# A change to a kernel

A Trainium2 kernel in Tile for eight cores. Each change is traced through the code before it is run; then its result is given, and at the end why.

## The inputs

From the reference program:

~~~python
kernel_name = 'mk_adj_resnorm_d1_adj_r2_fb550d'
_drawn_inputs = setup_float32
def setup_float32(seed: int=0):
    np.random.seed(seed)
    _w = jnp.asarray
    def _rec_inputs():
        import jax
        import jax.numpy as jnp
        _gk = jax.random.key(0)
        x = 7.22e-05 + 1 * jax.random.normal(jax.random.fold_in(_gk, 1), (2048, 512), jnp.float32)
        _w = (1.0 + jnp.arange(2048, dtype=jnp.float32)) ** (-0.5)
        _w = _w / _w.mean()
        _pij = jnp.clip(0.000976562 * _w[:, None] * _w[None, :], 0.0, 1.0)
        _a = jax.random.uniform(jax.random.fold_in(_gk, 2), (2048, 2048)) < _pij
        _a = jnp.logical_or(_a, jnp.swapaxes(_a, -1, -2))
        _a = jnp.logical_or(_a, jnp.eye(2048, dtype=bool))
        _af = _a.astype(jnp.float32)
        _d = jnp.maximum(_af.sum(-1), 1.0) ** (-0.5)
        _af = _af * _d[..., :, None] * _d[..., None, :]
        adj = _af
        return (x, adj)
    x, adj = _rec_inputs()
    def _L0_gnn_setup():
        import jax, jax.numpy as jnp
        import numpy as np
        N = 4096
        D = 512
        def adjacent_mat(adj):
            adj = adj + jnp.eye(adj.shape[0], dtype=adj.dtype)
            deg = jnp.sum(adj, axis=1)
            dinv = jnp.where(deg > 0, deg ** (-0.5), 0.0).astype(adj.dtype)
            return dinv[:, None] * adj * dinv[None, :]
        key = jax.random.key(0)
        k1, k2 = jax.random.split(key)
        x = jax.random.normal(k1, (N, D), dtype=jnp.float32)
        Coefficient2 = 1e-08 * jnp.ones((N, N), dtype=jnp.float32)
        A = jax.random.uniform(k2, (N, N), dtype=jnp.float32)
        return {'x': x, 'Coefficient2': Coefficient2, 'A': A}
    _L0_gnn_all = _L0_gnn_setup()
    _L0_gnn_in = {k: v for k, v in _L0_gnn_all.items() if k in ()}
    del _L0_gnn_all
    return {'x': x, 'adj': adj}
def setup_float32(seed=0):
    import zlib
    import numpy as np
    out = dict(_drawn_inputs(seed))
    spreads = {}
    factors = {}
    for name, (base, spread) in spreads.items():
        noise = np.random.default_rng([zlib.crc32(name.encode()), seed]).standard_normal(out[name].shape)
        drawn = base * np.exp(spread * noise) if base else spread * noise
        out[name] = jnp.asarray(drawn.astype(out[name].dtype))
    for name, factor in factors.items():
        out[name] = (out[name] * factor).astype(out[name].dtype)
    return out
def setup_inputs():
    return {k: jnp.asarray(v).astype(jnp.bfloat16) for k, v in setup_float32(0).items()}
~~~

## The kernel

This version passes the check below.

~~~python
import concourse.bass as bass
import concourse.tile as tile
from concourse import libnrt, mybir
from concourse.masks import make_identity
BF = mybir.dt.bfloat16
F32 = mybir.dt.float32
ALU = mybir.AluOpType
ACTF = mybir.ActivationFunctionType
AX = mybir.AxisListType
ET = mybir.EngineType
N, D, R, P, M = 2048, 512, 256, 128, 2
H = D // 2
G = [list(range(8))]
SYNC = mybir.DependencyInfo(mybir.DependencyClass.Sync, mybir.DependencyReason.DATA)
def input_shard_spec():
    return {"adj": (("core_a", "core_b", "hbm"), None)}
def kernel(tc, ins, outs):
    nc = tc.nc
    x, adj, out = ins["x"], ins["adj"], outs[0]
    with (
        tc.sbuf_pool(name="sbuf", bufs=1) as sb,
        tc.psum_pool(name="pst", bufs=4) as pst,
        tc.psum_pool(name="ps", bufs=1) as ps,
    ):
        T = lambda shape, dt, name: sb.tile(shape, dt, name=name)
        xp = [[T([P, 8, H], BF, f"x{h}{m}") for m in range(M)] for h in range(2)]
        ar = [T([P, N], BF, f"ar{m}") for m in range(M)]
        ac = [T([P, 8, R], BF, f"ac{m}") for m in range(M)]
        at = [T([P, 8, R], BF, f"at{m}") for m in range(M)]
        s = [T([P, 8, R], BF, f"s{m}") for m in range(M)]
        sd = [[T([P, R], BF, f"sd{m}{r}") for r in range(8)] for m in range(M)]
        NP = 26
        part = T([P, NP], F32, "part")
        pall = T([P, 8, NP], F32, "pall")
        w = [[T([P, H], BF, f"w{m}{h}") for h in range(2)] for m in range(M)]
        wall = [[T([P, 8, H], BF, f"wall{m}{h}") for h in range(2)] for m in range(M)]
        oa = T([P, D], BF, "oa")
        oalla = T([P, 8, D], BF, "oalla")
        ob = T([P, D], BF, "ob")
        oallb = T([P, 8, D], BF, "oallb")
        xv = x[:, :].rearrange("(r m p) d -> m p r d", p=P, m=M)
        shared = [pall[:]] + [a[:] for a in ac] + [wall[m][h][:] for m in range(M) for h in range(2)]
        shared += [oalla[:]] + [oallb[:]]
        with (
            tc.collective(replica_groups=G, shared_outs=shared, sems=15) as cc,
            tc.manual_schedule(engines={ET.PE, ET.DVE, ET.Activation, ET.SP, ET.Pool}),
        ):
            def gather(dst, src, i):
                inc = cc.remote_dma_broadcast_einops(dst, src, remote_sem=cc.sems[i], repeat="R p f -> S p R f")
                cc.wait_inc(cc.sems[i], inc, acquire=[dst])
            def swap(m):
                inc = cc.remote_dma_broadcast_einops(
                    ac[m][:],
                    ar[m][:].rearrange("p (s f) -> p s f", s=8),
                    remote_sem=cc.sems[5 + m],
                    rearrange="R p S f -> S p R f",
                )
                trig = cc.triggers[-1]
                cc.wait_inc(cc.sems[5 + m], inc, acquire=[ac[m][:]])
                return trig
            def loadx(h, m, r0, r1):
                return nc.sync.dma_start(out=xp[h][m][:, r0:r1, :], in_=xv[m][:, r0:r1, h * H : (h + 1) * H])
            def after(inst, dep):
                tc.add_manual_dep(inst.ins, dep.ins.name, SYNC, reason="order of the DMA queue")
            PIECES = [(0, 0, 1024), (0, 1024, 2048), (1, 0, 1024), (1, 1024, 1536), (1, 1536, 2048)]
            for m, c0, c1 in PIECES:
                nc.sync.dma_start(out=ar[m][:, c0:c1], in_=adj[m * P : (m + 1) * P, c0:c1])
            dz = T([P, 512], BF, "dz")
            nc.vector.memset(dz[:], 0.0)
            ones = T([P, 1], BF, "ones")
            nc.vector.memset(ones[:], 1.0)
            eps = T([P, 1], F32, "eps")
            nc.vector.memset(eps[:], 1e-5)
            warm = T([P, 1], F32, "warm")
            nc.scalar.activation(warm[:], eps[:], ACTF.Sqrt)
            ident = T([P, P], BF, "ident")
            make_identity(nc, ident[:])
            z = [[None, None], [None, None]]
            z[0] = [ps.tile([P, 512], F32, name=f"z0{m}", tag=f"z0{m}") for m in range(M)]
            dps = ps.tile([P, 512], F32, name="dps", tag="dps")
            def dummy(n, cols=512):
                for _ in range(n):
                    nc.tensor.matmul(dps[:, 0:cols], dz[:, 0:P], dz[:, 0:cols], start=True, stop=True)
            cp = ps.tile([P, M, 16], F32, name="cp", tag="cp")
            junk = T([P, 1024], BF, "junk")
            pts = [[pst.tile([P, 4, R], BF, name="pt", tag="pt") for hf in range(2)] for m in range(M)]
            def colsum(m, k0, k1):
                for k in range(k0, k1):
                    nc.tensor.matmul(
                        cp[:, m, k : k + 1], ar[m][:, k * P : (k + 1) * P], ones[:], start=True, stop=True
                    )
            def transp(m, k0, k1, par):
                for k in range(k0, k1):
                    if k % 2 in par:
                        nc.tensor.transpose(
                            pts[k % 2][k // 8][:, k // 2 % 4, m * P : (m + 1) * P],
                            ar[m][:, k * P : (k + 1) * P],
                            ident[:],
                        )
            def rowsum(m, c0, mid, c1, j):
                i = min(j, 1)
                if c1 > mid:
                    nc.scalar.activation(
                        junk[:, 0 : c1 - mid], ar[m][:, mid:c1], ACTF.Copy, accum_out=part[:, 19 + 5 * m + i : 20 + 5 * m + i]
                    )
                half = (mid - c0) // 2
                jv = T([P, half], F32, f"jv{m}{j}")
                return nc.vector.scalar_tensor_tensor(
                    jv[:],
                    ar[m][:, c0 : c0 + half],
                    0.0,
                    ar[m][:, c0 + half : mid],
                    ALU.add,
                    ALU.add,
                    accum_out=part[:, 16 + 5 * m + j : 17 + 5 * m + j],
                )
            nc.vector.memset(part[:], 0.0)
            pid_a = nc.scalar.partition_id()
            pid_p = nc.gpsimd.partition_id()
            colsum(0, 0, 8)
            transp(0, 0, 8, (0, 1))
            rowsum(0, 0, 512, 1024, 0)
            colsum(0, 8, 16)
            transp(0, 8, 16, (0, 1))
            rowsum(0, 1024, 1536, 2048, 1)
            g0 = nc.vector.tensor_copy(part[:, 0:16], cp[:, 0, :])
            colsum(1, 0, 8)
            rowsum(1, 0, 640, 1024, 0)
            colsum(1, 8, 12)
            g1 = rowsum(1, 1024, 1536, 1536, 1)
            colsum(1, 12, 16)
            rowsum(1, 1536, 1920, 2048, 2)
            nc.vector.tensor_tensor(part[:, 0:16], part[:, 0:16], cp[:, 1, :], ALU.add)
            transp(1, 0, 16, (0,))
            transp(1, 0, 16, (1,))
            swap(0)
            gather(pall[:], part[:], 0)
            after(loadx(0, 0, 0, 2), g0)
            after(loadx(0, 0, 2, 8), g1)
            dummy(2)
            cpd = ps.tile([P, 512], F32, name="cpd", tag="cp")
            nc.tensor.matmul(cpd[:], dz[:, 0:P], dz[:], start=True, stop=True)
            def add(m, r0, r1):
                q = slice(r0, r1)
                a = pts[m][0][:, q, :] if r1 <= 4 else at[m][:, q, :]
                eng = nc.gpsimd if (m, r0) in ((0, 6), (1, 4)) else nc.vector
                return eng.tensor_tensor(s[m][:, q, :], a, ac[m][:, q, :], ALU.add)
            def copy_at(m, r0, r1):
                nc.scalar.copy(at[m][:, r0:r1, :], pts[m][r0 // 4][:, r0 % 4 : r0 % 4 + r1 - r0, :])
            ga = add(0, 0, 4)
            after(swap(1), ga)
            for q in [(0, 1, 0, 2), (0, 1, 2, 5), (0, 1, 5, 8), (1, 0, 0, 4), (1, 0, 4, 8), (1, 1, 0, 4), (1, 1, 4, 8)]:
                l = loadx(*q)
                if q == (0, 1, 0, 2):
                    after(l, ga)
            copy_at(0, 4, 8)
            add(0, 6, 8)
            csum = T([P, 16], F32, "csum")
            rsum = T([P, 8, M], F32, "rsum")
            deg = T([P, 16], F32, "deg")
            msk = T([P, 16], mybir.dt.uint32, "msk")
            sq = T([P, 16], F32, "sq")
            dinv = T([P, 8, M], F32, "dinv")
            nc.vector.memset(dinv[:], 0.0)
            nc.vector.reduce_sum(csum[:], pall[:, :, 0:16].rearrange("p r k -> p k r"), AX.X)
            nc.vector.reduce_sum(rsum[:], pall[:, :, 16:26].rearrange("p r (m c) -> p r m c", m=M), AX.X)
            nc.vector.scalar_tensor_tensor(
                deg[:], csum[:], 2.0, rsum[:].rearrange("p r m -> p (r m)"), ALU.add, ALU.add
            )
            nc.scalar.activation(sq[:], deg[:], ACTF.Sqrt)
            nc.vector.tensor_single_scalar(msk[:], deg[:], 0.0, ALU.is_gt)
            add(0, 4, 5)
            nc.vector.reciprocal(sq[:], sq[:])
            nc.vector.copy_predicated(dinv[:].rearrange("p r m -> p (r m)"), msk[:], sq[:])
            copy_at(1, 4, 8)
            dmy = T([P, M], F32, "dmy")
            c2 = T([P, M], F32, "c2")
            V, A = nc.vector, nc.scalar
            nc.gpsimd.tensor_copy(dmy[:], dinv[:, bass.ds(pid_p, 1), :].rearrange("p o m -> p (o m)"))
            nc.gpsimd.tensor_tensor(c2[:], dmy[:], dmy[:], ALU.mult)
            nc.gpsimd.tensor_scalar_mul(c2[:], c2[:], 2.0)
            add(1, 4, 6)
            v = [[T([P, H], F32, f"v{m}{h}") for h in range(2)] for m in range(M)]
            def own(m, h):
                nc.gpsimd.tensor_scalar_mul(
                    v[m][h][:], xp[h][m][:, bass.ds(pid_p, 1), :].rearrange("p o f -> p (o f)"), c2[:, m : m + 1]
                )
            def scale(eng, m, r):
                d = dinv[:, r, m : m + 1]
                if eng is nc.scalar:
                    nc.scalar.mul(sd[m][r][:], s[m][:, r, :], d)
                else:
                    nc.vector.tensor_scalar_mul(sd[m][r][:], s[m][:, r, :], d)
            scale(V, 0, 0)
            scale(V, 0, 1)
            scale(A, 0, 2)
            scale(V, 0, 3)
            scale(A, 0, 4)
            add(0, 5, 6)
            scale(V, 0, 5)
            scale(A, 0, 6)
            add(1, 0, 2)
            scale(V, 0, 7)
            scale(V, 1, 0)
            scale(A, 1, 1)
            add(1, 2, 4)
            scale(V, 1, 2)
            scale(A, 1, 3)
            scale(V, 1, 4)
            scale(A, 1, 5)
            add(1, 6, 8)
            scale(V, 1, 6)
            scale(A, 1, 7)
            copy_at(0, 0, 4)
            copy_at(1, 0, 4)
            own(0, 0)
            own(1, 0)
            def mm1(z, m, h, mm, r0):
                for r in range(r0, r0 + 4):
                    nc.tensor.matmul(
                        z[:, 0:H],
                        sd[mm][r][:, m * P : (m + 1) * P],
                        xp[h][mm][:, r, :],
                        start=(mm == 0 and r == 0),
                        stop=(mm == 1 and r == 7),
                    )
            def evac(z, m, h):
                nc.vector.scalar_tensor_tensor(
                    w[m][h][:], z[:, 0:H], dmy[:, m : m + 1], v[m][h][:], ALU.mult, ALU.add
                )
                gather(wall[m][h][:], w[m][h][:], 1 + 2 * h + m)
            for mm in range(M):
                for r in range(8):
                    for m in range(M):
                        nc.tensor.matmul(
                            z[0][m][:, 0:H],
                            sd[mm][r][:, m * P : (m + 1) * P],
                            xp[0][mm][:, r, :],
                            start=(mm == 0 and r == 0),
                            stop=(mm == 1 and r == 7),
                        )
            for m in range(M):
                evac(z[0][m], m, 0)
            for m in range(M):
                own(m, 1)
            z[1] = [pst.tile([P, 512], F32, name=f"z1{m}", tag="pt") for m in range(M)]
            for m, i in ((0, 0), (1, 0), (0, 1), (1, 1), (0, 2), (0, 3), (1, 2), (1, 3)):
                mm1(z[1][m], m, 1, i // 2, i % 2 * 4)
                if i == 3:
                    evac(z[1][m], m, 1)
            xown = lambda h, m: xp[h][m][:, bass.ds(pid_a, 1), :].rearrange("p o f -> p (o f)")
            ya = [dps[:, 0:H], cpd[:, 0:H]]
            yb = [ps.tile([P, H], F32, name=f"yb{b}", tag=f"z0{b}") for b in range(2)]
            KS = [(mm, r) for mm in range(M) for r in range(8)]
            def finish(st, tag, meanwhile=lambda mv: None):
                mv = T([P, 2], F32, f"mv{tag}")
                sd_ = T([P, 1], F32, f"std{tag}")
                rs = T([P, 1], F32, f"rs{tag}")
                nc.vector.bn_aggr(mv[:], st[:])
                nc.scalar.activation(sd_[:], mv[:, 1:2], ACTF.Sqrt, bias=eps[:])
                meanwhile(mv)
                nc.vector.reciprocal(rs[:], sd_[:])
                return mv, rs
            for h in range(2):
                nc.scalar.copy(ya[h], xown(h, 0))
            for b in range(2):
                for h in range(2):
                    nc.scalar.copy(yb[b][h * 64 : h * 64 + 64, :], xown(h, 1)[b * 64 : b * 64 + 64, :])
            def tile_b(b, ks):
                for i in ks:
                    mm, r = KS[i]
                    for h in range(2):
                        nc.tensor.matmul(
                            yb[b][h * 64 : h * 64 + 64, :],
                            at[mm][:, r, P + b * 64 : P + b * 64 + 64],
                            wall[mm][h][:, r, :],
                            start=False,
                            stop=(i == 15),
                            skip_group_check=True,
                            tile_position=(0, 64 * h),
                        )
            EARLY = 1
            sta = T([P, 2, 6], F32, "sta")
            for h in range(2):
                for i, (mm, r) in enumerate(KS):
                    if (h, i) == (1, 8):
                        tile_b(0, range(EARLY))
                    nc.tensor.matmul(
                        ya[h],
                        at[mm][:, r, 0:P],
                        wall[mm][h][:, r, :],
                        start=False,
                        stop=(i == 15),
                        skip_group_check=True,
                    )
                nc.vector.bn_stats(sta[:, h, :], ya[h])
            yca = T([P, H], F32, "yca")
            mv, rs = finish(
                sta, "a", lambda mv: nc.vector.tensor_scalar(yca[:], ya[0], mv[:, 0:1], None, ALU.subtract)
            )
            nc.scalar.mul(oa[:, 0:H], yca[:], rs[:])
            nc.vector.tensor_scalar(oa[:, H:D], ya[1], mv[:, 0:1], rs[:], ALU.subtract, ALU.mult)
            nc.scalar.dma_start(out=out[0:P, :], in_=oa[:])
            for b in range(2):
                c = b * 64
                tile_b(b, range(0 if b else EARLY, 16))
                stb = T([P, 2, 6], F32, f"stb{b}")
                nc.vector.bn_stats(stb[:, 0, :], yb[b][:])
                nc.vector.tensor_copy(stb[0:64, 1, :], stb[64:128, 0, :])
                nc.vector.tensor_copy(stb[64:128, 1, :], stb[0:64, 0, :])
                yc = T([P, H], F32, f"yc{b}")
                mv, rs = finish(
                    stb,
                    f"b{b}",
                    lambda mv: nc.vector.tensor_scalar(
                        yc[64:128, :], yb[b][64:128, :], mv[64:128, 0:1], None, ALU.subtract
                    ),
                )
                nc.scalar.mul(ob[c : c + 64, H:D], yc[64:128, :], rs[64:128, :])
                nc.vector.tensor_scalar(
                    ob[c : c + 64, 0:H], yb[b][0:64, :], mv[0:64, 0:1], rs[0:64, :], ALU.subtract, ALU.mult
                )
            ov = out[:, :].rearrange("(r q) d -> q r d", r=8)
            steps = []
            for h in range(2):
                q = slice(h * H, (h + 1) * H)
                steps.append((ov[0:P, :, q], oalla[:, :, q], oa[:, q]))
            for b in range(2):
                q = slice(b * 64, b * 64 + 64)
                steps.append((ov[P + b * 64 : P + b * 64 + 64], oallb[q], ob[q]))
            for arm in tc.SwitchCoreId([ET.Pool, ET.SP]):
                base = arm.logical - arm.logical % 8
                ph = lambda r: libnrt.logical_to_physical_core_id(base + r, arm.node_id_4)
                mask = lambda r: libnrt.get_dma_mask_from_physical(ph(r), ph(0))
                near = [r for r in range(1, 8) if bin(mask(r)).count("1") == 16]
                far = [r for r in range(1, 8) if r not in near]
                dst = libnrt.PhysicalAddress.from_phys(ph(0), arm.node_id_4)
                r = arm.logical - base
                for i, (_, every, own) in enumerate(steps if r else []):
                    cc.remote_dma(
                        every[:, r, :],
                        own,
                        remote_sem=cc.sems[7 + 2 * i + (r in far)],
                        pid=dst.pnc,
                        routing_id=dst.rid,
                        dma_engine_mask=mask(r),
                    )
                if r == 0:
                    for i, (view, every, own) in enumerate(steps):
                        if i == 3:
                            nc.sync.dma_start(out=out[P:R, :], in_=ob[:])
                        for g, grp in enumerate((near, far)):
                            total = sum(bin(mask(r)).count("1") for r in grp)
                            cc.wait_inc(cc.sems[7 + 2 * i + g], total, acquire=[every[:, r, :] for r in grp])
                            todo = list(grp)
                            while todo:
                                r0 = r1 = todo.pop(0)
                                while todo and todo[0] == r1 + 1:
                                    r1 = todo.pop(0)
                                nc.sync.dma_start(out=view[:, r0 : r1 + 1, :], in_=every[:, r0 : r1 + 1, :])
~~~

## The check

Each version is built for the chip and then run in the instruction-level simulator with its race detector on. The run must end, and the outputs must be finite and agree with the reference within bounds. A version can fail by a data race, a semaphore race, a deadlock, NaN or inf, wrong values, a read of memory that it has not written, or a refusal by the build. The simulator fills memory that was never written with NaN and refuses most reads of bytes that still belong to an earlier tile. Tile gives a tile its slot at its first write; tiles of one tag take their slots in the order in which the code first writes them, while other ready work may be reordered; a deadlock over slots is found when the kernel is built.

## Change 1, to the kernel above

~~~diff
--- before.py
+++ after.py
@@ -42,7 +42,7 @@
         shared = [pall[:]] + [a[:] for a in ac] + [wall[m][h][:] for m in range(M) for h in range(2)]
         shared += [oalla[:]] + [oallb[:]]
         with (
-            tc.collective(replica_groups=G, shared_outs=shared, sems=15) as cc,
+            tc.collective(replica_groups=G, shared_outs=shared, sems=8) as cc,
             tc.manual_schedule(engines={ET.PE, ET.DVE, ET.Activation, ET.SP, ET.Pool}),
         ):
             def gather(dst, src, i):
@@ -135,8 +135,8 @@
             transp(1, 0, 16, (1,))
             swap(0)
             gather(pall[:], part[:], 0)
-            after(loadx(0, 0, 0, 2), g0)
-            after(loadx(0, 0, 2, 8), g1)
+            after(loadx(0, 0, 0, 3), g0)
+            after(loadx(0, 0, 3, 8), g1)
             dummy(2)
             cpd = ps.tile([P, 512], F32, name="cpd", tag="cp")
             nc.tensor.matmul(cpd[:], dz[:, 0:P], dz[:], start=True, stop=True)
@@ -197,13 +197,13 @@
             scale(V, 0, 3)
             scale(A, 0, 4)
             add(0, 5, 6)
+            scale(V, 0, 7)
             scale(V, 0, 5)
             scale(A, 0, 6)
             add(1, 0, 2)
-            scale(V, 0, 7)
+            add(1, 2, 4)
             scale(V, 1, 0)
             scale(A, 1, 1)
-            add(1, 2, 4)
             scale(V, 1, 2)
             scale(A, 1, 3)
             scale(V, 1, 4)
@@ -321,6 +321,7 @@
                     ob[c : c + 64, 0:H], yb[b][0:64, :], mv[0:64, 0:1], rs[0:64, :], ALU.subtract, ALU.mult
                 )
             ov = out[:, :].rearrange("(r q) d -> q r d", r=8)
+            SEM = [0, 1, 2, 3, 4, 5, 6, 7]
             steps = []
             for h in range(2):
                 q = slice(h * H, (h + 1) * H)
@@ -340,7 +341,7 @@
                     cc.remote_dma(
                         every[:, r, :],
                         own,
-                        remote_sem=cc.sems[7 + 2 * i + (r in far)],
+                        remote_sem=cc.sems[SEM[2 * i + (r in far)]],
                         pid=dst.pnc,
                         routing_id=dst.rid,
                         dma_engine_mask=mask(r),
@@ -351,7 +352,7 @@
                             nc.sync.dma_start(out=out[P:R, :], in_=ob[:])
                         for g, grp in enumerate((near, far)):
                             total = sum(bin(mask(r)).count("1") for r in grp)
-                            cc.wait_inc(cc.sems[7 + 2 * i + g], total, acquire=[every[:, r, :] for r in grp])
+                            cc.wait_inc(cc.sems[SEM[2 * i + g]], total, acquire=[every[:, r, :] for r in grp])
                             todo = list(grp)
                             while todo:
                                 r0 = r1 = todo.pop(0)
~~~

### Trace

1. Hunks in order.
 - `sems=15` becomes `sems=8`.
 - The two loads of `xp[0][0]` split at r = 3 instead of 2.
 - `scale(V, 0, 7)` moves ahead of `scale(V, 0, 5)`, and `add(1, 2, 4)` moves ahead of `scale(V, 1, 0)`. They touch `sd`, `s[1]`, `pts[1][0]` and `ac[1]`.
 - `SEM = [0, ..., 7]` is new.
 - The output sends and core 0's output waits use `cc.sems[SEM[2 * i + ...]]` in place of index 7 + 2i + far.

2. Does every index fit eight semaphores? `gather(pall[:], part[:], 0)` uses 0. `gather(wall[m][h][:], w[m][h][:], 1 + 2 * h + m)` uses 1, 2, 3, 4 for (h,m) = (0,0), (0,1), (1,0), (1,1). `cc.sems[5 + m]` uses 5 and 6. The output steps use i=0: 0, 1; i=1: 2, 3; i=2: 4, 5; i=3: 6, 7. The largest is 7, so indexing closes. Before the change the outputs used 7 to 14, disjoint from 0 to 6; now only 7 is unshared.

3. Load split. The two loads write r 0..2 and 3..7 of `xp[0][0]`, covering all eight rows once, and matmuls read r by r under the same tile. The `after` edges still point at `g0` and `g1`, both written earlier. `add(0, 0, 4)` touches no `xp`. Coverage is complete.

4. Scale order. `scale(V, 0, 7)` reads `s[0][:, 7, :]`, which `add(0, 6, 8)` writes earlier on GpSimd, and `dinv`, written by `copy_predicated`. Both writers precede it. `scale(V, 0, 5)` still follows `add(0, 5, 6)`.

5. `add(1, 2, 4)` has r1 = 4, so it reads `pts[1][0][:, 2:4, :]` on VectorE: one PSUM and one SBUF input, which is legal. Its producers, `transp(1, 0, 16, (1,))` and `swap(1)`, come earlier in the code, and `scale(V, 1, 2)` and `scale(A, 1, 3)` still come later. `swap(1)` waits only on `ga`, which does not depend on the moved lines, so no cycle appears.

6. Reuse of semaphore 0: can an output increment reach core 0 before its wait for `pall`? Sender r's `oa` needs `wall` from every core, core 0 included. Core 0's `w` comes from `z` times `dmy`, with `sd` scaled by `dinv`, and `dinv` comes from `pall`. So core 0 has passed that wait before any sender can finish `oa`. Semaphores 5 and 6 close likewise: `ac` feeds `s`, `sd` and `z`, hence core 0's `w`.

7. Reuse of semaphore 4: it counts arrivals of `wall[1][1]` and then step i=2, near group, the `ob[0:64]` sends. Take near sender r and another core q. Sender r needs its own copies of all `wall` pieces to finish `ob`. That shows that q's broadcast landed at r, not that it landed at core 0. Core 0's piece of `wall[1][1]` is sent once core 0's `w[1][1]` exists, and that value reads no gathered `wall`. After this gather core 0 sends nothing more: `steps if r else []` is empty for r = 0. Nothing that r awaits can therefore follow core 0's wait on semaphore 4.

8. Concretely, q's write to core 0 is late, while r has all eight pieces, finishes block 0 and issues its remote DMA into core 0 with `remote_sem=cc.sems[4]`. Its 16 increments (near means a mask of 16 bits) can stand in for q's missing ones. Core 0's wait for `wall[1][1]` can then pass with q's slice not landed. The Trainium skill's DMA page describes this arithmetic: when DMAs in flight share one semaphore, later completions fill an earlier wait's count.

9. Semaphores 1, 2 and 3 are shared with step 0 far, step 1 near and step 1 far. Whether a wait there blocks a later `wall` send on core 0 depends on where `wait_inc` places it, which the printed lines do not show. Semaphore 4 does not depend on that, since no later send from core 0 exists.

10. Could different destinations for `wall` and `oallb` save it? `every[:, r, :]` keeps the data bytes apart, but the shared counter is what releases the PE reads of `wall[1][1]`. Separate buffers do not order increments.

11. Weighing: the load split and reorder close, and semaphores 0, 5, 6 and 7 close through data dependence. Semaphore 4 has an increment from another core that is unordered with core 0's earlier wait. A stale `wall` read or wrong values would only follow on some timings, whereas the missing order holds on every schedule. The race detector should report a semaphore race first.

Verdict before the run: it fails with a semaphore race (chance of passing: 6 in 100).

### Result

The version failed with a semaphore race.

~~~text
concourse.bass_interp.WorkerRaceCondition: Worker process crashed during simulation: 1 (exit code 1)
Worker 1 raised bass_rust.SemaphoreRace: core 1 (I-595) increments semaphore 103:collective_2_88 from 16 to 32 and is ordered neither after PE (I-3677)'s wait for it >= 16 nor after core 0 (I-370) (incremented it to 2), core 2 (I-370) (incremented it to 4), core 1 (I-370) (incremented it to 6), core 6 (I-370) (incremented it to 8), core 5 (I-370) (incremented it to 10), core 7 (I-370) (incremented it to 12), core 4 (I-370) (incremented it to 14), core 3 (I-370) (incremented it to 16), which that wait counted: on hardware it may land first and be what that wait saw instead.
~~~

## Trying a fix

Steps 7 and 8 found it: core 1's 16 to 32 is a near output send, and PE's wait for 16 counts eight `wall` increments of 2. That fits index 2 or 4. Step 9's indices 1 to 3 share the fault, since `wait_inc` holds no send. All four need fresh output slots.

~~~diff
--- before.py
+++ after.py
@@ -43,5 +43,5 @@
         shared += [oalla[:]] + [oallb[:]]
         with (
-            tc.collective(replica_groups=G, shared_outs=shared, sems=8) as cc,
+            tc.collective(replica_groups=G, shared_outs=shared, sems=12) as cc,
             tc.manual_schedule(engines={ET.PE, ET.DVE, ET.Activation, ET.SP, ET.Pool}),
         ):
@@ -322,5 +322,5 @@
                 )
             ov = out[:, :].rearrange("(r q) d -> q r d", r=8)
-            SEM = [0, 1, 2, 3, 4, 5, 6, 7]
+            SEM = [0, 8, 9, 10, 11, 5, 6, 7]
             steps = []
             for h in range(2):
~~~

Outputs leave indices 1 to 4 to the `wall` gathers. The reused 0, 5 and 6 are safe: every reader of `pall` and `ac` on core 0 precedes its `w`, which every output sender needs. The largest index is 11 of twelve, below the original fifteen. The remaining risk is an order on 0, 5 or 6 that the detector does not see, or a fault hidden in the moved loads and scales; both look small. Chance of passing: 91 in 100.

The patched version passed the check.

The run bears out that taking the outputs off indices 1 to 4 is enough and that 0, 5 and 6 may be reused. The failing message names one of the four slots; that the other three are unsafe too is read from the code. The patched version was not run on a chip. The patch cures the fault without adding a wait. It gives up part of the saving: twelve semaphores, not eight, against fifteen before. The load split and both reorders stay and passed together, so none is proven alone.

## Why change 1 failed

The settled rule for a wait for at least a count is that another core's increment that it did not count must be ordered after the wait, or after all the increments that it counted. A sender's own arrivals of the same gather give neither. On core 0 the PE waits for `wall` follow the last `mm1`, and no later send of core 0 depends on them. Before the change the outputs had indices 7 to 14 to themselves.

On a chip, the message says, the increment "may land first and be what that wait saw instead"; no run shows it (not run).

The trace in hindsight. Steps 7 and 8 decided it: a core's own arrivals of a gather do not prove core 0's. The named slot 4 fits the counts in the message, but so does 2. Step 9 rested on unseen placement ("where `wait_inc` places it"); `wait_inc` holds no engine by default, and the `ya` matmuls follow every `mm1`, so slots 1 to 3 are unordered too.

Step 1's list of what the moved lines touch leaves out `s[0]` and `dinv`, which `scale(V, 0, 7)` reads. Step 5, "`swap(1)` waits only on `ga`", is false: it also reads `ar[1]`, filled by three loads. Its list of producers also leaves out `transp(0, 0, 8, (0, 1))`, which fills the other columns of `pts[1][0]` and comes earlier too. Step 11, "0, 5, 6 and 7 close through data dependence", is false for 7, which has no earlier use. The patched version's reuse of 0, 5 and 6 supports step 6.

To carry over. When a change folds cross-core sends onto a gather's semaphores, check for each slot that the later send is ordered after the receiver's earlier wait, as through `pall` and `ac` here, or after all the increments which that wait counted; the sender having received its own copy of the gather is not enough.
